# A change to a kernel

A Trainium2 kernel in raw Bass. Each change is traced through the code before it is run; then its result is given, and at the end why.

## The inputs

From the reference program:

~~~python
kernel_name = 'mk_cond_seq_d2_seqx_r2_886ad0'
~~~

The reference program's inputs, by name, type and shape:

~~~text
x: float32 [8, 512, 512]
cond_2048: float32 [8, 1024]
mask_BxS_ik0: int32 [8, 512]
mask_BxSx1_fk1: float32 [8, 512, 1]
L0_cond_norm_scale: float32 [512]
L0_cond_norm_bias: float32 [512]
L0_cond_Wq: float32 [512, 512]
L0_cond_bq: float32 [512]
L0_cond_Wk: float32 [512, 512]
L0_cond_bk: float32 [512]
L0_cond_Wv: float32 [512, 512]
L0_cond_bv: float32 [512]
L0_cond_film_emb_W: float32 [1024, 1024]
L0_cond_film_emb_b: float32 [1024]
L0_cond_film_norm_scale: float32 [512]
L0_cond_film_norm_bias: float32 [512]
L0_cond_film_out_W: float32 [512, 512]
L0_cond_film_out_b: float32 [512]
L1_cond_ln_w: float32 [512]
L1_cond_ln_b: float32 [512]
L1_cond_Wq: float32 [512, 512]
L1_cond_bq: float32 [512]
L1_cond_Wk: float32 [512, 512]
L1_cond_bk: float32 [512]
L1_cond_Wv: float32 [512, 512]
L1_cond_bv: float32 [512]
L1_cond_W_emb: float32 [1024, 1024]
L1_cond_b_emb: float32 [1024]
L1_cond_ln2_w: float32 [512]
L1_cond_ln2_b: float32 [512]
L1_cond_W_out: float32 [512, 512]
L1_cond_b_out: float32 [512]
~~~

## The kernel

This version passes the check below. Parts that the changes do not touch are left out, as marked.

~~~python
from contextlib import ExitStack
import concourse.bass as bass
from concourse import mybir
F32 = mybir.dt.float32
F32R = mybir.dt.float32r
I32 = mybir.dt.int32
ALU = mybir.AluOpType
ACT = mybir.ActivationFunctionType
AX_X = mybir.AxisListType.X
P = 128
BATCHES, SEQ, DIM, EMB = 8, 512, 512, 1024
TILES = SEQ // P
CHUNKS = DIM // P
EMB_CHUNKS = EMB // P
LAYERS = 2
HEADS = (16, 8)
ITERS = LAYERS * BATCHES
# ... lines 18 to 20 left out
Q, K, V, O = range(4)
SPLIT_ORDER = (K, V, Q, O)
FILM_PARTS = 4
FILM_COLS = 2 * DIM // FILM_PARTS
RAW_PARTS = ([("weights", 0, m) for m in (K, V, Q)] + [("film", 0, n) for n in range(FILM_PARTS)]
             + [("weights", 0, O)] + [("film", 1, n) for n in range(FILM_PARTS)]
             + [("weights", 1, m) for m in SPLIT_ORDER])
VCOLS = P + 2
BCOLS = P + 4
GROUP = 256
PARAMS = 5 * CHUNKS + 2 * CHUNKS
LN_SCALE, LN_BIAS, BK, FILM_SCALE, FILM_BIAS, FILM_EMB_BIAS = (r * CHUNKS for r in range(6))
def build_program(nc, a, out):
    with ExitStack() as ctx:
        def sb(name, shape, dt=F32):
            return ctx.enter_context(nc.sbuf_tensor(name, shape, dt))
        def sem(name):
            return ctx.enter_context(nc.semaphore(name))
        x_mid = nc.dram_tensor("x_between_layers", [BATCHES, SEQ, DIM], F32).ap()
# ... lines 40 to 44 left out
        w_high = [sb(f"w_high_{n}", [P, CHUNKS, DIM], F32R) for n in "qkvo"]
        w_low = [sb(f"w_low_{n}", [P, CHUNKS, DIM], F32R) for n in "qkvo"]
        raw = sb("raw_weights", [P, 2 * CHUNKS, DIM])
# ... lines 48 to 57 left out
        masked_in = sb("masked_in", [P, BATCHES, TILES], I32)
# ... lines 59 to 83 left out
        att_of = [sb(f"att_{n}", [P, CHUNKS, BCOLS]) for n in range(LAYERS)]
        q_rsum = sb("q_rsum", [P, TILES, HEADS[0]])
        y = sb("y", [P, TILES, DIM])
        y_stats = sb("y_stats", [P, TILES, 6])
        y_moments = sb("y_moments", [P, TILES, 2])
        y_var = sb("y_var", [P, TILES])
        y_rstd = sb("y_rstd", [P, TILES])
        gate = sb("gate", [P, 2, SEQ])
# ... lines 92 to 114 stand in the diff
        w_high_ready, w_low_ready = sem("w_high_ready"), sem("w_low_ready")
        x_tile_loaded = [sem(f"x_tile_loaded_{t}") for t in range(TILES)]
        x_loaded, x_stats_done, x_moments_done, x_scale_done, xn_ready = (
            sem("x_loaded"), sem("x_stats_done"), sem("x_moments_done"), sem("x_scale_done"), sem("xn_ready"))
        xT_psum, xT_ready, xT_high_ready, xT_low_ready = (
            sem("xT_psum"), sem("xT_ready"), sem("xT_high_ready"), sem("xT_low_ready"))
        k_psum, k_max_done, k_max_turned, k_top_step, k_shift_ready, k_shift_spread, k_shift_rows_ready, k_shifted, k_exp_ready = (
            sem("k_psum"), sem("k_max_done"), sem("k_max_turned"), sem("k_top_step"),
            sem("k_shift_ready"), sem("k_shift_spread"), sem("k_shift_rows_ready"), sem("k_shifted"), sem("k_exp_ready"))
        v_psum, v_ready, v_masks_ready = sem("v_psum"), sem("v_ready"), sem("v_masks_ready")
        q_psum, q_biased, q_max_done, q_shifted, q_exp_ready = (
            sem("q_psum"), sem("q_biased"), sem("q_max_done"), sem("q_shifted"), sem("q_exp_ready"))
        att_done, att_step, att_built, att_turned, att_ready = (
            sem("att_done"), sem("att_step"), sem("att_built"), sem("att_turned"), sem("att_ready"))
        qT_psum, qT_ready = sem("qT_psum"), sem("qT_ready")
        y_psum, q_rsum_done, y_ready, y_stats_done, y_moments_done, y_scale_done, yn_ready = (
            sem("y_psum"), sem("q_rsum_done"), sem("y_ready"), sem("y_stats_done"),
            sem("y_moments_done"), sem("y_scale_done"), sem("yn_ready"))
        yT_psum, gate_ready, g_high_ready, g_low_ready = (
            sem("yT_psum"), sem("gate_ready"), sem("g_high_ready"), sem("g_low_ready"))
        o_psum, res_loaded, res_biased, o_added, stored = (
            sem("o_psum"), sem("res_loaded"), sem("res_biased"), sem("o_added"), sem("stored"))
        last_stored = sem("last_stored")
        table_loaded = sem("table_loaded")
        minus_half_ready, head_blocks_ready = sem("minus_half_ready"), sem("head_blocks_ready")
        waits_passed = sem("waits_passed")
# ... lines 141 to 148 stand in the diff
        def run_iterations(eng, iteration, output_stage):
            for layer in range(LAYERS):
                first, last = layer * BATCHES, layer * BATCHES + BATCHES - 1
                iteration(layer, first, first > 0, True)
                with eng.Fori(first + 1, last) as i:
                    iteration(layer, i, True, True)
                iteration(layer, last, True, last + 1 < ITERS)
            output_stage(LAYERS - 1, ITERS - 1)
        def fixed(i, value):
            return isinstance(i, int) and i == value
        LAST_0, FIRST_1 = BATCHES - 1, BATCHES
        @block.sync
        def _(sp):
            def key(layer, name):
                return a[("L0_cond_", "L1_cond_")[layer] + name]
            def load_raw(n):
                kind, layer, part = RAW_PARTS[n]
                if n >= 2:
                    kind_before = RAW_PARTS[n - 2][0]
                    used = sum(p[0] == kind_before for p in RAW_PARTS[:n - 1])
                    if kind_before == "film":
                        sp.wait_ge(film_used, used)
                    else:
                        sp.wait_ge(w_low_ready, CHUNKS * used)
                slot = raw[:, n % 2 * CHUNKS:(n % 2 + 1) * CHUNKS, :]
                if kind == "film":
                    slot = slot.rearrange("p c (h n) -> p (c h) n", n=FILM_COLS)
                    weights = key(layer, ("film_emb_W", "W_emb")[layer])[:, part * FILM_COLS:(part + 1) * FILM_COLS]
                else:
                    weights = key(layer, NAMES[layer][part])
                sp.dma_start(slot, weights.rearrange("(c p) n -> p c n", p=P)).then_inc(raw_loaded[n % 2], 16)
            def load_x(i, layer):
                if layer:
                    sp.wait_ge(stored, 16 * (i - BATCHES + 1))
                sp.dma_start(x_in[:, :, :], rows(source[layer], i - BATCHES * layer)).then_inc(x_loaded, 16)
            def load_bias(layer, m, to, loaded):
                sp.dma_start(to, key(layer, BIAS_NAMES[layer][m]).partition_broadcast(P)).then_inc(loaded, 16)
            def load_params(layer):
                at = 0
                for name in PARAM_NAMES[layer]:
                    n = a[name].shape[0] // P
                    sp.dma_start(param_in[at:at + n, layer, :], a[name].rearrange("(c p) -> c p", p=P))\
                      .then_inc(params_loaded[layer], 16)
                    at += n
# ... lines 193 to 197 left out
            sp.dma_start(emb, a["cond_2048"]).then_inc(emb_loaded, 16)
# ... lines 199 to 201 left out
            sp.dma_start(v_mask[:, BATCHES:ITERS, :],
# ... lines 203 to 206 left out
            load_bias(0, O, bias_o[:, :], bias_o_loaded)
            load_raw(2)
            def iteration(layer, i, with_output, with_next):
                if fixed(i, FIRST_1):
                    load_raw(15)
                if with_next:
                    sp.wait_ge(xT_psum, CHUNKS * (i + 1))
                    load_x(i + 1, 1 if fixed(i, LAST_0) else layer)
# ... lines 215 to 217 left out
                if with_output:
                    load_residual(0 if fixed(i, FIRST_1) else layer, i - 1)
                if fixed(i, LAST_0):
                    for n in range(10, 15):
                        load_raw(n)
                    sp.wait_ge(q_biased, TILES * BATCHES)
                    load_bias(1, Q, bias_q[:, :], bias_q_loaded)
                    sp.wait_ge(att_built, BATCHES)
                    load_bias(1, V, bias_v_row, bias_v_loaded)
                if with_output:
                    store(0 if fixed(i, FIRST_1) else layer, i - 1)
                if fixed(i, FIRST_1):
                    sp.wait_ge(res_biased, TILES * BATCHES)
                    load_bias(1, O, bias_o[:, :], bias_o_loaded)
            def load_residual(layer, j):
                sp.dma_start(x_res[:, :, :], rows(source[layer], j - BATCHES * layer)).then_inc(res_loaded, 16)
            def store(layer, j):
                sp.wait_ge(o_added, TILES * (j + 1))
                sp.dma_start(rows(target[layer], j - BATCHES * layer), x_res[:, :, :]).then_inc(stored, 16)
                wait_apart(sp, stored, 16 * (j + 1))
            def output_stage(layer, j):
                load_residual(layer, j)
                for t in range(TILES):
                    sp.wait_ge(o_added, TILES * j + t + 1)
                    sp.dma_start(rows(target[layer], j - BATCHES * layer)[:, t, :], x_res[:, t, :])\
# ... lines 243 to 247 left out
        def _(pe):
            def split_product(dst, lhs_high, lhs_low, rhs_high, rhs_low, before=None):
                for c in range(CHUNKS):
                    if before is not None:
                        before(c)
                    for n, (lhs, rhs) in enumerate(((lhs_high, rhs_high), (lhs_high, rhs_low), (lhs_low, rhs_high))):
                        last = pe.matmul(dst, lhs(c), rhs[:, c, :], start=(c == 0 and n == 0),
                                         stop=(c == CHUNKS - 1 and n == 2))
                return last
            def project(dst, t, m, before=None):
                return split_product(dst, lambda c: xT_high[:, c, t * P:(t + 1) * P],
                                     lambda c: xT_low[:, c, t * P:(t + 1) * P], w_high[m], w_low[m], before)
            def weights_split(layer, n):
# ... lines 261 to 278 stand in the diff
                    pe.wait_ge(xn_ready, TILES * (i + 1))
                if c >= 2:
                    pe.wait_ge(xT_ready, CHUNKS * i + c - 1)
                elif not fixed(i, 0):
                    pe.wait_ge(qT_ready, TILES * (i - 1) + c + 3)
                for t in range(TILES):
                    mm = pe.transpose(psum_t[:, c % 2, t, :], x_in[:, t, c * P:(c + 1) * P], ident[:, :])
                mm.then_inc(xT_psum, 1)
            def turn_y(j, c):
# ... lines 288 to 293 left out
                for t in range(TILES):
                    mm = pe.transpose(psum_t[:, c % 2, t, :], y[:, t, c * P:(c + 1) * P], ident[:, :])
                mm.then_inc(yT_psum, 1)
            def out_projection(layer, j, t, alone=False):
# ... lines 298 to 305 left out
                split_product(psum_w[:, t % 2, :], lambda c: gT_high[:, c, t * P:(t + 1) * P],
                              lambda c: gT_low[:, c, t * P:(t + 1) * P], w_high[O], w_low[O],
# ... lines 308 to 313 left out
            def turn_params(layer):
                pe.wait_ge(params_loaded[layer], 16 * len(PARAM_NAMES[layer]))
                pe.transpose(psum_w[:, layer, 0:PARAMS], param_in[:, layer, :], ident[0:PARAMS, 0:PARAMS])\
                  .then_inc(params_turned, 1)
            def turn_condition():
                pe.wait_ge(emb_silu, 1)
                for c in range(EMB_CHUNKS):
                    mm = pe.transpose(psum_w[:, 1, P + c * BATCHES:P + (c + 1) * BATCHES],
# ... lines 322 to 333 stand in the diff
                    pe.wait_ge(xT_low_ready, CHUNKS * i + c + 1)
                if fixed(i, FIRST_1):
                    weights_split(1, 0)
                for t in range(TILES):
                    if not fixed(i, 0):
                        if t == 0:
                            pe.wait_ge(y_ready, TILES * (i - 1) + 3)
                        if t == 2:
                            pe.wait_ge(y_ready, TILES * i)
                    if with_output and t == 3:
                        turn_y(i - 1, 0)
                        turn_y(i - 1, 1)
                    project(psum_k[:, t, :], t, K, k_ready if t == 0 else None).then_inc(k_psum, 1)
                def v_projection(t):
# ... lines 348 to 354 stand in the diff
                if fixed(i, 0):
                    turn_params(1)
                    turn_condition()
                    pe.wait_ge(params_ready, 1)
                if with_output:
                    turn_y(i - 1, 2)
                    turn_y(i - 1, 3)
                v_projection(0)
                v_projection(1)
                pe.wait_ge(k_max_done, TILES * (i + 1))
                if with_output:
                    pe.wait_ge(gate_ready, CHUNKS * (i - 1) + 3)
                else:
                    pe.wait_ge(xT_ready, CHUNKS * i + 3)
# ... lines 369 to 388 stand in the diff
                    if t < 2:
                        pe.wait_ge(v_ready, TILES * i + t + 3)
# ... lines 391 to 398 stand in the diff
                for g in range(CHUNKS):
                    for t in range(TILES):
# ... lines 401 to 408 stand in the diff
                        mm = pe.transpose(att_turned_psum[:, g, :], att_of[layer][:, g, 0:P], ident[:, :])
                    mm.then_inc(att_turned, 1)
                def turn_q(t):
                    pe.wait_ge(q_exp_ready, TILES * i + t + 1)
# ... lines 413 to 420 stand in the diff
                            pe.wait_ge(xT_ready, CHUNKS * i + 4)
                    else:
                        pe.wait_ge(qT_ready, TILES * i + t - 1)
                    for c in range(CHUNKS):
                        mm = pe.transpose(psum_t[:, t % 2, c, :], q[:, t, c * P:(c + 1) * P], ident[:, :])
                    mm.then_inc(qT_psum, 1)
                def attend(t):
# ... lines 428 to 431 left out
                        pe.wait_ge(y_ready, TILES * i + t - 1)
                    for g in range(CHUNKS):
                        mm = pe.matmul(y_psum_of(t)[:, g, 0:BCOLS], qT[:, t, g, :], att_of[layer][:, g, :],
                                       start=True, stop=True)
                    mm.then_inc(y_psum, 1)
                out_layer = 0 if fixed(i, FIRST_1) else layer
                if with_output:
# ... lines 439 to 444 stand in the diff
                turn_q(1)
                if with_output and with_next:
# ... lines 447 to 458 stand in the diff
                if with_next:
                    turn_x(i + 1, 3)
                attend(3)
                if not with_next:
                    for t in range(1, TILES):
                        out_projection(out_layer, i - 1, t)
            run_iterations(pe, iteration, output_stage)
        @block.vector
        def _(dve):
# ... lines 468 to 477 left out
            def next_xn(i):
                dve.wait_ge(x_scale_done, 2 * (i + 1))
                dve.wait_ge(x_moments_done, TILES * (i + 1))
                for t in range(TILES):
                    dve.tensor_scalar(x_in[:, t, :], x_in[:, t, :], x_moments[:, t, 0:1], x_rstd[:, t:t + 1],
                                      ALU.subtract, ALU.mult).then_inc(xn_ready, 1)
            def split_weights(layer, n):
                m = SPLIT_ORDER[n]
                slot = RAW_PARTS.index(("weights", layer, m)) % 2
                for c in range(CHUNKS):
                    dve.wait_ge(w_high_ready, CHUNKS * (4 * layer + n) + c + 1)
                    dve.tensor_tensor(w_low[m][:, c, :], raw[:, slot * CHUNKS + c, :], w_high[m][:, c, :],
                                      ALU.subtract).then_inc(w_low_ready, 1)
# ... lines 491 to 499 left out
            def copy_params(layer):
                dve.wait_ge(params_turned, layer + 1)
                dve.tensor_copy(params[:, layer, :], psum_w[:, layer, 0:PARAMS]).then_inc(params_ready, 1)
            next_xn(0)
            copy_params(0)
            split_weights(0, 0)
            dve.wait_ge(masks_loaded, 32)
            m0, m1 = slice(0, BATCHES), slice(BATCHES, ITERS)
            dve.memset(sum_mask[:, m1, :], 1.0).then_inc(masks_step, 1)
            dve.tensor_scalar(k_mask[:, m0, :], masked_in[:, :, :], 1.0, MASKED_0,
                              ALU.is_equal, ALU.mult).then_inc(masks_step, 1)
            dve.tensor_scalar(v_mask[:, m0, :], masked_in[:, :, :], 1.0, None, ALU.not_equal).then_inc(masks_step, 1)
            dve.tensor_scalar(sum_mask[:, m0, :], masked_in[:, :, :], 1.0, None, ALU.not_equal).then_inc(masks_step, 1)
            dve.tensor_scalar(k_mask[:, m1, :], v_mask[:, m1, :], -1.0, 1.0, ALU.mult, ALU.add).then_inc(masks_step, 1)
            dve.wait_ge(masks_step, 5)
# ... lines 515 to 520 stand in the diff
                shift = film_shift[:, at, :].rearrange("p b c -> p c b")
                def param(r):
# ... lines 523 to 537 stand in the diff
                dve.wait_ge(y_moments_done, TILES * (j + 1))
                for t in range(TILES):
                    dve.tensor_scalar(y[:, t, :], y[:, t, :], y_moments[:, t, 0:1], y_rstd[:, t:t + 1],
                                      ALU.subtract, ALU.mult).then_inc(yn_ready, 1)
            def split_gate(j, c):
                dve.wait_ge(g_high_ready, CHUNKS * j + c + 1)
                dve.tensor_tensor(gT_low[:, c, :], gate[:, c % 2, :], gT_high[:, c, :], ALU.subtract)\
                   .then_inc(g_low_ready, 1)
            def add_residual(j, t):
                dve.wait_ge(o_psum, TILES * j + t + 1)
# ... lines 548 to 559 stand in the diff
                att = att_of[layer]
                if with_output:
                    normalise_y(i - 1)
                for t in range(TILES):
                    dve.wait_ge(k_psum, TILES * i + t + 1)
                    mask = k_mask[:, bass.ds(i, 1), t:t + 1].rearrange("p a t -> p (a t)")
                    if t == 0:
                        dve.tensor_scalar(k_max[:, :], psum_k[:, t, :], mask, None, ALU.add).then_inc(k_max_done, 1)
                    else:
                        dve.wait_ge(k_max_done, TILES * i + t)
                        dve.scalar_tensor_tensor(out=k_max[:, :], in0=psum_k[:, t, :], scalar=mask,
                                                 in1=k_max[:, :], op0=ALU.add, op1=ALU.max).then_inc(k_max_done, 1)
# ... lines 572 to 579 stand in the diff
                dve.wait_ge(k_max_turned, i + 1)
                dve.tensor_reduce(k_top[:, 0, :], psum_t[:, 0, :, :], AX_X, ALU.max).then_inc(k_top_step, 1)
                dve.wait_ge(k_top_step, 3 * i + 1)
                dve.tensor_tensor(k_top[:, 1, :], k_top[:, 0, :], params[:, layer, BK:BK + CHUNKS], ALU.add).then_inc(k_top_step, 1)
                dve.wait_ge(k_top_step, 3 * i + 2)
                dve.tensor_tensor(k_top[:, 2, :], params[:, layer, BK:BK + CHUNKS], k_top[:, 1, :], ALU.subtract).then_inc(k_top_step, 1)
                dve.wait_ge(k_top_step, 3 * i + 3)
# ... lines 587 to 592 stand in the diff
                       .then_inc(k_shifted, 1)
                if fixed(i, 0):
                    split_weights(0, 2)
# ... lines 596 to 601 stand in the diff
                    next_x(i + 1)
                for t in range(TILES):
                    dve.wait_ge(q_psum, TILES * i + t + 1)
                    dve.tensor_tensor(q[:, t, :], psum_w[:, t % 2, :], bias_q[:, :], ALU.add)\
                       .then_inc(q_biased, 1)
# ... lines 607 to 612 stand in the diff
                dve.tensor_copy(att_sums[:, :, :], att_psum[:, :, P:VCOLS]).then_inc(att_step, 1)
                dve.wait_ge(att_step, ATT_STEPS * i + 1)
                dve.reciprocal(att_scale[:, 0, :], att_sums[:, :, 0]).then_inc(att_step, 1)
                dve.wait_ge(att_step, ATT_STEPS * i + 2)
                dve.tensor_tensor(att_scale[:, 1, :], att_scale[:, 0, :], att_sums[:, :, 1], ALU.mult)\
                   .then_inc(att_step, 1)
                for g in range(CHUNKS):
                    dve.scalar_tensor_tensor(out=att[:, g, 0:P], in0=att_psum[:, g, 0:P],
                                             scalar=att_scale[:, 0, g:g + 1], in1=head_blocks[layer][:, :],
                                             op0=ALU.mult, op1=ALU.mult).then_inc(att_step, 1)
                dve.wait_ge(att_step, ATT_STEPS * (i + 1))
                for g in range(CHUNKS):
                    mm = dve.scalar_tensor_tensor(out=att[:, g, 0:P], in0=bias_v[:, g, :],
# ... lines 626 to 637 stand in the diff
                if fixed(i, LAST_0):
                    split_weights(1, 0)
                if with_output and with_next:
                    add_residual(i - 1, 2)
# ... lines 642 to 649 stand in the diff
                    dve.reciprocal(rsum, ps[:, :, P:P + per_group]).then_inc(q_rsum_done, 1)
                    dve.wait_ge(q_rsum_done, TILES * i + t + 1)
                    dve.tensor_tensor(
                        y[:, t, :].rearrange("p (g h e) -> p g h e", g=CHUNKS, h=per_group),
                        ps[:, :, 0:P].rearrange("p g (h e) -> p g h e", h=per_group),
                        rsum.unsqueeze(3).to_broadcast([P, CHUNKS, per_group, width]), ALU.mult).then_inc(y_ready, 1)
                    for s in range(t - 1, t + 1) if t % 2 else ():
                        dve.wait_ge(y_ready, TILES * i + s + 1)
                        dve.bn_stats(y_stats[:, s, :], y[:, s, :]).then_inc(y_stats_done, 1)
                for t in range(TILES):
# ... lines 660 to 671 stand in the diff
        @block.scalar
        def _(act):
            def split_weights(layer, n):
# ... lines 675 to 684 stand in the diff
                    if c >= 2:
                        act.wait_ge(xT_low_ready, CHUNKS * i + c - 1)
                    act.activation(xT[:, c % 2, :], psum_t[:, c % 2, :, :].rearrange("p t s -> p (t s)"),
                                   ACT.Identity, scale=params[:, layer, LN_SCALE + c:LN_SCALE + c + 1],
                                   bias=params[:, layer, LN_BIAS + c:LN_BIAS + c + 1]).then_inc(xT_ready, 1)
                    act.wait_ge(xT_ready, CHUNKS * i + c + 1)
                    act.copy(xT_high[:, c, :], xT[:, c % 2, :]).then_inc(xT_high_ready, 1)
# ... lines 692 to 695 left out
            split_weights(0, 0)
            act.wait_ge(params_ready, 1)
            scale_x(0, 0)
            act.wait_ge(emb_loaded, 16)
            act.activation(emb, emb, ACT.Silu).then_inc(emb_silu, 1)
            split_weights(0, 1)
            split_weights(0, 2)
            def activate(j, c):
# ... lines 704 to 707 left out
                act.activation(gate[:, c % 2, :], psum_t[:, c % 2, :, :].rearrange("p t s -> p (t s)"), ACT.Silu,
                               scale=film_scale[:, cond, c:c + 1].rearrange("p a c -> p (a c)"),
                               bias=film_shift[:, cond, c:c + 1].rearrange("p a c -> p (a c)")).then_inc(gate_ready, 1)
                act.wait_ge(gate_ready, CHUNKS * j + c + 1)
                act.copy(gT_high[:, c, :], gate[:, c % 2, :]).then_inc(g_high_ready, 1)
            def output_stage(layer, j):
                for c in range(CHUNKS):
                    activate(j, c)
            def iteration(layer, i, with_output, with_next):
# ... lines 717 to 722 stand in the diff
                                   ACT.Copy, scale=v_mask[:, bass.ds(i, 1), t:t + 1].rearrange("p a t -> p (a t)"))\
# ... lines 724 to 731 stand in the diff
                mask_v(TILES - 1)
                for t in range(TILES):
                    act.wait_ge(k_shifted, TILES * i + t + 1)
# ... lines 735 to 749 stand in the diff
                preload_silu()
# ... lines 751 to 756 stand in the diff
            run_iterations(act, iteration, output_stage)
        @block.gpsimd
        def _(pool):
            def scale_of(moments, var, rstd, count, done, i):
                wait_apart(pool, count, TILES * (i + 1))
                pool.tensor_scalar(var[:, :], moments[:, :, 1], EPS, None, ALU.add).then_inc(done, 1)
                pool.wait_ge(done, 2 * i + 1)
                pool.tensor_tensor(rstd[:, :], var[:, :], minus_half[:, :], ALU.pow).then_inc(done, 1)
            def split_x(i):
                for c in range(CHUNKS):
                    pool.wait_ge(xT_high_ready, CHUNKS * i + c + 1)
                    pool.tensor_tensor(xT_low[:, c, :], xT[:, c % 2, :], xT_high[:, c, :], ALU.subtract)\
# ... lines 769 to 777 left out
            for layer in range(LAYERS):
                width = DIM // HEADS[layer]
                steps = [(head_blocks[layer][:, :], 0.0), (att_of[layer][:, :, :], 0.0)]
                for h in range(P // width):
                    at = slice(h * width, (h + 1) * width)
                    steps += [(att_of[layer][at, :, P + h:P + h + 1], 1.0), (head_blocks[layer][at, at], 1.0)]
                for piece, value in steps:
# ... lines 785 to 790 left out
            def bias_residual(j):
                pool.wait_ge(res_loaded, 16 * (j + 1))
                for t in range(TILES):
                    pool.tensor_tensor(x_res[:, t, :], x_res[:, t, :], bias_o[:, :], ALU.add)\
# ... lines 795 to 797 left out
            def iteration(layer, i, with_output, with_next):
# ... lines 799 to 805 left out
                if with_next:
                    scale_of(x_moments, x_var, x_rstd, x_moments_done, x_scale_done, i + 1)
                if with_output:
                    bias_residual(i - 1)
                for t in range(TILES):
                    pool.wait_ge(q_max_done, TILES * i + t + 1)
                    rows_q = q[:, t, :].rearrange("p (h e) -> p h e", e=width)
                    pool.tensor_tensor(rows_q, rows_q, q_max[:, t, 0:HEADS[layer]].unsqueeze(2)
                                       .to_broadcast([P, HEADS[layer], width]), ALU.subtract).then_inc(q_shifted, 1)
                if with_next:
# ... lines 816 to 820 left out
NAMES = ({Q: "Wq", K: "Wk", V: "Wv", O: "film_out_W"}, {Q: "Wq", K: "Wk", V: "Wv", O: "W_out"})
BIAS_NAMES = ({Q: "bq", K: "bk", V: "bv", O: "film_out_b"}, {Q: "bq", K: "bk", V: "bv", O: "b_out"})
# ... lines 823 to 827 left out
def kernel(**inputs):
# ... lines 829 to 838 left out
    out = nc.dram_tensor("out_x", (BATCHES, SEQ, DIM), F32, kind="ExternalOutput").ap()
# ... lines 840 to 842 left out
~~~

## The check

Each version is built for the chip and then run in the instruction-level simulator with its race detector on. The run must end, and the outputs must be finite and agree with the reference within bounds. A version can fail by a data race, a semaphore race, a deadlock, NaN or inf, wrong values, a read of memory that it has not written, or a refusal by the build. The simulator fills memory that was never written with NaN and refuses most reads of bytes that still belong to an earlier tile. The race detector takes semaphore waits and drains, with what follows from them, as order. Queue order serves between TensorE's matmuls and transposes, except in the row-tile case below; on another engine it does not order a compute instruction's write after an earlier compute instruction's read, whatever the distance. It also counts as data races, when nothing orders them, two engines on one PSUM bank and 32-partition quadrant, reads included; two matmuls from different row tiles of one tiling mode into one bank and quadrant; and two Pool instructions in which different Q7 cores both read or both write the same 16 partitions, the cores being counted from each operand's start partition. A wait on an engine's compute instruction covers its earlier compute instructions. Most reads of SBUF or PSUM bytes last written under another tensor's name are refused, padding included.

## Change 1, to the kernel above

~~~diff
--- before.py
+++ after.py
@@ -92,23 +92,25 @@
         gT_high = sb("gT_high", [P, CHUNKS, SEQ], F32R)
         gT_low = sb("gT_low", [P, CHUNKS, SEQ], F32R)
         emb = gate[0:BATCHES, :, :].rearrange("p a n -> p (a n)")
-        embT = sb("embT", [P, EMB_CHUNKS, BATCHES])
+        emb_parts = sb("emb_parts", [P, EMB_CHUNKS, 2 * BATCHES], F32R)
+        film_sums = sb("film_sums", [P, 2 * CHUNKS, BATCHES])
         psum_t = ctx.enter_context(nc.psum_tensor("psum_t", [P, 2, CHUNKS, P], F32))
         psum_w = ctx.enter_context(nc.psum_tensor("psum_w", [P, 2, DIM], F32))
         psum_k = ctx.enter_context(nc.psum_tensor("psum_k", [P, TILES, DIM], F32))
         quads = psum_k[:, :, :].rearrange("p a (b n) -> p (a b) n", n=GROUP)
         att_turned_psum = psum_k[:, 0, :].rearrange("p (g n) -> p g n", n=P)
         att_psum = quads[:, 0:CHUNKS, :]
-        film_psum = psum_t[:, 1, 0, 0:2 * CHUNKS * BATCHES].rearrange("p (c b) -> p c b", b=BATCHES)
+        film_psum = psum_t[:, 1, :, :].rearrange("p a (c b) -> p (a c) b", b=2 * BATCHES)[:, 0:2 * CHUNKS, :]
         def y_psum_of(t):
             at = CHUNKS * (t % 2)
             return quads[:, at:at + CHUNKS, :]
         params_loaded = [sem("params_loaded_0"), sem("params_loaded_1")]
         params_turned, params_ready = sem("params_turned"), sem("params_ready")
         masks_loaded, consts_step, masks_step = sem("masks_loaded"), sem("consts_step"), sem("masks_step")
-        emb_loaded, emb_silu, emb_turned, embT_ready = (
-            sem("emb_loaded"), sem("emb_silu"), sem("emb_turned"), sem("embT_ready"))
-        film_used, film_step = sem("film_used"), sem("film_step")
+        emb_loaded, emb_silu, emb_turned, emb_parts_ready = (
+            sem("emb_loaded"), sem("emb_silu"), sem("emb_turned"), sem("emb_parts_ready"))
+        film_high_ready, film_low_ready, film_used, film_step = (
+            sem("film_high_ready"), sem("film_low_ready"), sem("film_used"), sem("film_step"))
         raw_loaded = [sem("raw_loaded_0"), sem("raw_loaded_1")]
         bias_q_loaded, bias_v_loaded, bias_v_ready, bias_o_loaded = (
             sem("bias_q_loaded"), sem("bias_v_loaded"), sem("bias_v_ready"), sem("bias_o_loaded"))
@@ -141,8 +143,12 @@
         MASK_STEPS = 6
         HEAD_BLOCK_PIECES = sum(2 + 2 * (h // CHUNKS) for h in HEADS)
         ATT_STEPS = 3 + CHUNKS
-        FILM_STEPS = 5
+        FILM_STEPS = 6
         block = ctx.enter_context(nc.Block())
+        def film_slot(layer, part):
+            n = RAW_PARTS.index(("film", layer, part))
+            return raw[:, n % 2 * CHUNKS:(n % 2 + 1) * CHUNKS, :], raw_loaded[n % 2], 16 * (n // 2 + 1)
+        FILM_AT = (O, K)
         def wait_apart(eng, semaphore, value):
             eng.wait_ge(semaphore, value)
             eng.sem_inc(waits_passed, 1)
@@ -261,18 +267,23 @@
                 pe.wait_ge(w_high_ready, CHUNKS * (4 * layer + n + 1))
                 pe.wait_ge(w_low_ready, CHUNKS * (4 * layer + n + 1))
             def film_part(layer, part):
-                n = RAW_PARTS.index(("film", layer, part))
-                weights = raw[:, n % 2 * CHUNKS:(n % 2 + 1) * CHUNKS, :].rearrange("p c (h n) -> p (c h) n", n=FILM_COLS)
-                pe.wait_ge(raw_loaded[n % 2], 16 * (n // 2 + 1))
+                pe.wait_ge(film_low_ready, CHUNKS * (FILM_PARTS * layer + part + 1))
                 if part == 0:
                     if layer:
                         pe.wait_ge(gate_ready, CHUNKS * LAST_0)
                     else:
                         pe.wait_ge(xT_ready, CHUNKS)
+                    pe.wait_ge(emb_parts_ready, 2)
+                high, low = (w[FILM_AT[layer]][:, :, :].rearrange("p c (h n) -> p (c h) n", n=FILM_COLS)
+                             for w in (w_high, w_low))
                 for m in range(FILM_COLS // P):
+                    at = part * (FILM_COLS // P) + m
                     for c in range(EMB_CHUNKS):
-                        mm = pe.matmul(film_psum[:, part * (FILM_COLS // P) + m, :], weights[:, c, m * P:(m + 1) * P],
-                                       embT[:, c, :], start=(c == 0), stop=(c == EMB_CHUNKS - 1))
+                        pe.matmul(film_psum[:, at, :], high[:, c, m * P:(m + 1) * P], emb_parts[:, c, :],
+                                  start=(c == 0), stop=(c == EMB_CHUNKS - 1), skip_group_check=True)
+                        mm = pe.matmul(film_psum[:, at, 0:BATCHES], low[:, c, m * P:(m + 1) * P],
+                                       emb_parts[:, c, 0:BATCHES], start=False, stop=(c == EMB_CHUNKS - 1),
+                                       skip_group_check=True)
                 mm.then_inc(film_used, 1)
             def turn_x(i, c):
                 if c == 0:
@@ -322,12 +333,13 @@
                                       emb[:, c * P:(c + 1) * P], ident[0:BATCHES, 0:BATCHES])
                 mm.then_inc(emb_turned, 1)
             pe.wait_ge(consts_step, 3)
+            turn_params(0)
             turn_x(0, 0)
             turn_x(0, 1)
-            turn_params(0)
             turn_x(0, 2)
             turn_x(0, 3)
             def iteration(layer, i, with_output, with_next):
+                with_film, layer_film = fixed(i, 0) or fixed(i, LAST_0), int(fixed(i, LAST_0))
                 def k_ready(c):
                     if fixed(i, 0):
                         pe.wait_ge(w_low_ready, c + 1)
@@ -348,7 +360,7 @@
                     if t >= 2:
                         pe.wait_ge(v_ready, TILES * i + t - 1)
                     elif t == 1 and fixed(i, 0):
-                        pe.wait_ge(embT_ready, 1)
+                        pe.wait_ge(emb_parts_ready, 2)
                     project(psum_w[:, t % 2, :], t, V).then_inc(v_psum, 1)
                 if fixed(i, layer * BATCHES):
                     weights_split(layer, 1)
@@ -369,20 +381,14 @@
                 for c in range(CHUNKS):
                     mm = pe.transpose(psum_t[:, 0, c, :], k_max[:, c * P:(c + 1) * P], ident[:, :])
                 mm.then_inc(k_max_turned, 1)
-                if fixed(i, LAST_0):
-                    film_part(1, 0)
-                    film_part(1, 1)
                 v_projection(2)
                 pe.wait_ge(k_shift_ready, i + 1)
                 pe.matmul(psum_t[:, 0, :, :].rearrange("p c n -> p (c n)"), ones[:, :],
                           k_shift[:, :, :].rearrange("p c n -> p (c n)"), start=True, stop=True)\
                   .then_inc(k_shift_spread, 1)
                 v_projection(3)
-                if fixed(i, LAST_0):
-                    film_part(1, 2)
-                    film_part(1, 3)
-                if fixed(i, 0):
-                    film_part(0, 0)
+                if with_film:
+                    film_part(layer_film, 0)
                 if fixed(i, layer * BATCHES):
                     weights_split(layer, 2)
                 for t in range(TILES):
@@ -391,8 +397,8 @@
                     else:
                         pe.wait_ge(q_biased, TILES * i + t - 1)
                     project(psum_w[:, t % 2, :], t, Q).then_inc(q_psum, 1)
-                    if fixed(i, 0) and t % 2:
-                        film_part(0, 1 + t // 2)
+                    if with_film and t == 2:
+                        film_part(layer_film, 1)
                 pe.wait_ge(k_exp_ready, TILES * (i + 1))
                 pe.wait_ge(v_ready, TILES * (i + 1))
                 pe.wait_ge(v_masks_ready, 2 * (i + 1))
@@ -401,8 +407,8 @@
                         mm = pe.matmul(att_psum[:, g, 0:VCOLS], k_exp[:, t, g * P:(g + 1) * P], v[:, t, g, :],
                                        start=(t == 0), stop=(t == TILES - 1))
                 mm.then_inc(att_done, 1)
-                if fixed(i, 0):
-                    film_part(0, 3)
+                if with_film:
+                    film_part(layer_film, 2)
                 def turn_att():
                     pe.wait_ge(att_built, i + 1)
                     for g in range(CHUNKS):
@@ -413,8 +419,8 @@
                     if t == 0:
                         pe.wait_ge(k_shift_rows_ready, i + 1)
                     elif t == 1:
-                        if fixed(i, 0) or fixed(i, LAST_0):
-                            pe.wait_ge(film_step, FILM_STEPS * (2 if i else 1))
+                        if with_film:
+                            pe.wait_ge(film_step, FILM_STEPS * layer_film + 1)
                         elif with_output:
                             pe.wait_ge(gate_ready, CHUNKS * i)
                         else:
@@ -439,6 +445,8 @@
                     out_projection(out_layer, i - 1, 0)
                     if with_next:
                         out_projection(out_layer, i - 1, 1)
+                if with_film:
+                    film_part(layer_film, 3)
                 if layer == 0:
                     turn_att()
                 turn_q(0)
@@ -447,12 +455,15 @@
                     out_projection(out_layer, i - 1, 2)
                 turn_q(2)
                 turn_q(3)
+                if with_next and not with_output:
+                    turn_x(i + 1, 0)
+                    turn_x(i + 1, 1)
                 attend(0)
                 attend(1)
                 if with_next:
-                    turn_x(i + 1, 0)
-                    turn_x(i + 1, 1)
                     if with_output:
+                        turn_x(i + 1, 0)
+                        turn_x(i + 1, 1)
                         out_projection(out_layer, i - 1, 3)
                     turn_x(i + 1, 2)
                 attend(2)
@@ -515,6 +526,14 @@
             dve.tensor_scalar(k_mask[:, m1, :], k_mask[:, m1, :], MASKED_1, None, ALU.mult).then_inc(masks_step, 1)
             dve.wait_ge(masks_step, MASK_STEPS)
             split_weights(0, 1)
+            def split_film(layer, part):
+                slot = film_slot(layer, part)[0]
+                for c in range(CHUNKS):
+                    done = CHUNKS * (FILM_PARTS * layer + part) + c + 1
+                    dve.wait_ge(film_high_ready, done)
+                    dve.tensor_tensor(w_low[FILM_AT[layer]][:, c, :], slot[:, c, :], w_high[FILM_AT[layer]][:, c, :],
+                                      ALU.subtract)\
+                       .then_inc(film_low_ready, 1)
             def film(layer):
                 at = slice(layer * BATCHES, (layer + 1) * BATCHES)
                 scale = film_scale[:, at, :].rearrange("p b c -> p c b")
@@ -523,15 +542,18 @@
                     return params[:, layer, r:r + CHUNKS].unsqueeze(2).to_broadcast([P, CHUNKS, BATCHES])
                 steps = FILM_STEPS * layer
                 dve.wait_ge(film_used, FILM_PARTS * (layer + 1))
-                dve.tensor_tensor(scale, film_psum[:, 0:CHUNKS, :], param(FILM_EMB_BIAS), ALU.add).then_inc(film_step, 1)
+                dve.tensor_reduce(film_sums[:, :, :], film_psum.rearrange("p c (h b) -> p c b h", h=2), AX_X, ALU.add)\
+                   .then_inc(film_step, 1)
                 dve.wait_ge(film_step, steps + 1)
+                dve.tensor_tensor(scale, film_sums[:, 0:CHUNKS, :], param(FILM_EMB_BIAS), ALU.add).then_inc(film_step, 1)
+                dve.wait_ge(film_step, steps + 2)
                 dve.scalar_tensor_tensor(out=shift, in0=scale, scalar=1.0, in1=param(FILM_BIAS),
                                          op0=ALU.add, op1=ALU.mult).then_inc(film_step, 1)
-                dve.wait_ge(film_step, steps + 2)
+                dve.wait_ge(film_step, steps + 3)
                 dve.scalar_tensor_tensor(out=scale, in0=scale, scalar=1.0, in1=param(FILM_SCALE),
                                          op0=ALU.add, op1=ALU.mult).then_inc(film_step, 1)
-                dve.tensor_tensor(shift, shift, film_psum[:, CHUNKS:2 * CHUNKS, :], ALU.add).then_inc(film_step, 1)
-                dve.wait_ge(film_step, steps + 4)
+                dve.tensor_tensor(shift, shift, film_sums[:, CHUNKS:2 * CHUNKS, :], ALU.add).then_inc(film_step, 1)
+                dve.wait_ge(film_step, steps + 5)
                 dve.tensor_tensor(shift, shift, param(FILM_EMB_BIAS + CHUNKS), ALU.add).then_inc(film_step, 1)
             def normalise_y(j):
                 dve.wait_ge(y_scale_done, 2 * (j + 1))
@@ -548,12 +570,12 @@
                 dve.wait_ge(res_biased, TILES * j + t + 1)
                 dve.tensor_tensor(x_res[:, t, :], x_res[:, t, :], psum_w[:, t % 2, :], ALU.add).then_inc(o_added, 1)
             def output_stage(layer, j):
-                normalise_y(j)
                 for c in range(CHUNKS):
                     split_gate(j, c)
                 for t in range(TILES):
                     add_residual(j, t)
             def iteration(layer, i, with_output, with_next):
+                with_film, layer_film = fixed(i, 0) or fixed(i, LAST_0), int(fixed(i, LAST_0))
                 heads = HEADS[layer]
                 per_group = heads // CHUNKS
                 width = DIM // heads
@@ -572,8 +594,11 @@
                 if fixed(i, 0):
                     dve.wait_ge(emb_turned, 1)
                     copy_params(1)
-                    dve.tensor_copy(embT[:, :, :].rearrange("p c b -> p (c b)"),
-                                    psum_w[:, 1, P:P + EMB_CHUNKS * BATCHES]).then_inc(embT_ready, 1)
+                    condition = psum_w[:, 1, P:P + EMB_CHUNKS * BATCHES].rearrange("p (c b) -> p c b", b=BATCHES)
+                    dve.tensor_copy(emb_parts[:, :, 0:BATCHES], condition).then_inc(emb_parts_ready, 1)
+                    dve.wait_ge(emb_parts_ready, 1)
+                    dve.tensor_tensor(emb_parts[:, :, BATCHES:2 * BATCHES], condition, emb_parts[:, :, 0:BATCHES],
+                                      ALU.subtract).then_inc(emb_parts_ready, 1)
                 if with_output:
                     for c in range(CHUNKS):
                         split_gate(i - 1, c)
@@ -587,6 +612,8 @@
                 dve.tensor_tensor(k_shift[:, :, :], ident[:, :].unsqueeze(1).to_broadcast([P, CHUNKS, P]),
                                   k_top[:, 2, :].unsqueeze(2).to_broadcast([P, CHUNKS, P]), ALU.mult)\
                    .then_inc(k_shift_ready, 1)
+                if with_film:
+                    split_film(layer_film, 0)
                 dve.wait_ge(k_shift_rows_ready, i + 1)
                 for t in range(TILES):
                     dve.tensor_tensor(k_exp[:, t, :], psum_k[:, t, :], k_shift_rows[:, :], ALU.add)\
@@ -596,6 +623,7 @@
                     v_bias_blocks(0)
                     dve.wait_ge(bias_q_loaded, 16)
                 if fixed(i, FIRST_1):
+                    split_weights(1, 2)
                     v_bias_blocks(1)
                     dve.wait_ge(bias_q_loaded, 32)
                 if with_next:
@@ -607,6 +635,10 @@
                     dve.wait_ge(q_biased, TILES * i + t + 1)
                     dve.tensor_reduce(q_max[:, t, 0:heads], q[:, t, :].rearrange("p (h e) -> p h e", e=width),
                                       AX_X, ALU.max).then_inc(q_max_done, 1)
+                    if with_film and t == 0:
+                        split_film(layer_film, 1)
+                if with_film:
+                    split_film(layer_film, 2)
                 if with_next:
                     next_xn(i + 1)
                 dve.wait_ge(att_done, i + 1)
@@ -626,12 +658,14 @@
                                                   scalar=att_scale[:, 1, g:g + 1], in1=att[:, g, 0:P],
                                                   op0=ALU.mult, op1=ALU.add)
                 mm.then_inc(att_ready if layer else att_built, 1)
-                if fixed(i, 0) or fixed(i, LAST_0):
-                    film(1 if i else 0)
                 if with_output:
                     add_residual(i - 1, 0)
-                    if with_next:
-                        add_residual(i - 1, 1)
+                if with_film:
+                    split_film(layer_film, 3)
+                if with_output and with_next:
+                    add_residual(i - 1, 1)
+                if with_film:
+                    film(layer_film)
                 if layer == 0:
                     dve.wait_ge(att_turned, i + 1)
                     dve.tensor_copy(att[:, :, 0:P], att_turned_psum).then_inc(att_ready, 1)
@@ -642,8 +676,6 @@
                 for t in range(TILES):
                     if t == 2 and with_output and with_next:
                         add_residual(i - 1, 3)
-                        if fixed(i, LAST_0):
-                            split_weights(1, 1)
                     ps = y_psum_of(t)
                     rsum = q_rsum[:, t, 0:heads].rearrange("p (g h) -> p g h", g=CHUNKS)
                     dve.wait_ge(y_psum, TILES * i + t + 1)
@@ -660,12 +692,14 @@
                     wait_apart(dve, y_stats_done, TILES * i + t + 1)
                     dve.bn_aggr(y_moments[:, t, :], y_stats[:, t, :]).then_inc(y_moments_done, 1)
                 if not with_next:
-                    for t in range(1, TILES):
-                        add_residual(i - 1, t)
+                    add_residual(i - 1, 1)
+                    normalise_y(i)
+                    add_residual(i - 1, 2)
+                    add_residual(i - 1, 3)
                 if fixed(i, 0):
                     split_weights(0, 3)
                 if fixed(i, LAST_0):
-                    split_weights(1, 2)
+                    split_weights(1, 1)
                 if fixed(i, FIRST_1):
                     split_weights(1, 3)
             run_iterations(dve, iteration, output_stage)
@@ -675,10 +709,20 @@
                 m = SPLIT_ORDER[n]
                 at = RAW_PARTS.index(("weights", layer, m))
                 act.wait_ge(raw_loaded[at % 2], 16 * (at // 2 + 1))
+                if m == FILM_AT[layer]:
+                    act.wait_ge(film_used, FILM_PARTS * (layer + 1))
                 if layer:
                     act.wait_ge({K: k_psum, V: v_psum, Q: q_psum, O: o_psum}[m], TILES * BATCHES)
                 for c in range(CHUNKS):
                     act.copy(w_high[m][:, c, :], raw[:, at % 2 * CHUNKS + c, :]).then_inc(w_high_ready, 1)
+            def split_film(layer, part):
+                slot, loaded, count = film_slot(layer, part)
+                act.wait_ge(loaded, count)
+                before = FILM_PARTS * layer + part
+                if before:
+                    act.wait_ge(film_used, before)
+                for c in range(CHUNKS):
+                    act.copy(w_high[FILM_AT[layer]][:, c, :], slot[:, c, :]).then_inc(film_high_ready, 1)
             def scale_x(i, layer):
                 for c in range(CHUNKS):
                     act.wait_ge(xT_psum, CHUNKS * i + c + 1)
@@ -717,6 +761,7 @@
                 if with_output:
                     for c in range(CHUNKS):
                         activate(i - 1, c)
+                with_film, layer_film = fixed(i, 0) or fixed(i, LAST_0), int(fixed(i, LAST_0))
                 def mask_v(t):
                     act.wait_ge(v_psum, TILES * i + t + 1)
                     act.activation(v[:, t, :, 0:P], psum_w[:, t % 2, :].rearrange("p (g n) -> p g n", g=CHUNKS),
@@ -724,8 +769,11 @@
                        .then_inc(v_ready, 1)
                 if fixed(i, 0):
                     act.wait_ge(masks_step, MASK_STEPS)
-                for t in range(TILES - 1):
-                    mask_v(t)
+                mask_v(0)
+                if with_film:
+                    split_film(layer_film, 0)
+                mask_v(1)
+                mask_v(2)
                 act.wait_ge(k_shift_spread, i + 1)
                 act.copy(k_shift_rows[:, :], psum_t[:, 0, :, :].rearrange("p c n -> p (c n)"))\
                    .then_inc(k_shift_rows_ready, 1)
@@ -735,15 +783,20 @@
                     act.activation(k_exp[:, t, :], k_exp[:, t, :], ACT.Exp,
                                    bias=k_mask[:, bass.ds(i, 1), t:t + 1].rearrange("p a t -> p (a t)"))\
                        .then_inc(k_exp_ready, 1)
+                if with_film:
+                    split_film(layer_film, 1)
                 for t in range(TILES):
                     act.wait_ge(q_shifted, TILES * i + t + 1)
                     act.activation(q[:, t, :], q[:, t, :], ACT.Exp).then_inc(q_exp_ready, 1)
-                if fixed(i, LAST_0):
-                    split_weights(1, 0)
-                    split_weights(1, 1)
+                    if with_film and t == 2:
+                        split_film(layer_film, 2)
+                if with_film:
+                    split_film(layer_film, 3)
                 for t in range(TILES):
                     act.wait_ge(qT_psum, TILES * i + t + 1)
                     act.copy(qT[:, t, :, :], psum_t[:, t % 2, :, :]).then_inc(qT_ready, 1)
+                    if fixed(i, LAST_0) and t == 1:
+                        split_weights(1, 0)
                 if with_next:
                     scale_x(i + 1, 1 if fixed(i, LAST_0) else layer)
                 act.wait_ge(table_loaded, i + 2)
@@ -751,6 +804,7 @@
                 if fixed(i, 0):
                     split_weights(0, 3)
                 if fixed(i, LAST_0):
+                    split_weights(1, 1)
                     split_weights(1, 2)
                 if fixed(i, FIRST_1):
                     split_weights(1, 3)
~~~

### Trace

1. Hunks in order.
- Buffers: `embT` becomes F32R `emb_parts` [128, 8, 16]; `film_sums` [128, 8, 8] is new; `film_psum` becomes 8 blocks of 16 columns in `psum_t` half 1. New semaphores are `emb_parts_ready`, `film_high_ready` and `film_low_ready`.
- `FILM_STEPS` becomes 6. `film_slot` and `FILM_AT = (O, K)` are added.
- PE: film matmuls read `w_high`/`w_low[FILM_AT]`; `turn_params(0)` moves earlier; film parts move; the `turn_q(1)` wait becomes `6*layer+1`; `turn_x(1,0)` and `turn_x(1,1)` move before `attend(0)`.
- DVE: `split_film`, a reduce in `film`, two condition ops, moved residual adds, `normalise_y(15)` inside the last iteration, and `split_weights(1,1)` and `(1,2)` later.
- ACT: `split_film`, a `film_used` wait in `split_weights`, and moved layer-1 splits.

2. Raw parts. The indices are K0, V1, Q2, film0 3 to 6, O 7, film1 8 to 11, then K, V, Q, O of layer 1 at 12 to 15. Is a slot reloaded while ACT or DVE still reads it? `load_raw(5)` waits `film_used` 1. That follows PE's `film_low_ready` 4, DVE's `film_high_ready` 4 and ACT's `raw_loaded[1]` 32. Both readers of the slot are covered. `load_raw(10)` waits 5, 11 waits 6, 12 waits 7 and 13 waits 8, with the same chain. Only one load per slot semaphore is in flight, so the counts stay exact.

3. Borrowed weights, layer 0. `w_high[O]` and `w_low[O]` hold film parts in iteration 0, which has no out projection. Part p > 0 on ACT waits `film_used` p, so PE has read both halves and DVE has read the old high half. DVE's low write follows `film_high_ready`. The O split has `if m == FILM_AT[layer]: act.wait_ge(film_used, FILM_PARTS * (layer + 1))`, value 4. Closed.

4. Borrowed weights, layer 1. `split_film(1, 0)` writes `w_high[K]` at i = 7 with no `k_psum` wait. Can K projections still be reading? It follows `mask_v(0)`, which waits `v_psum` 29. PE issues `v_projection(0)` after all four K projections, and a wait on an engine's compute instruction covers its earlier compute instructions. DVE's `w_low[K]` write inherits this through `film_high_ready` 17. K of layer 1 is written only after `film_used` 8. Closed.

5. PSUM accumulation. For each `at`, c = 0 has the high matmul with start=True on 16 columns, then the low one with start=False on columns 0:8. The Trainium skill's PSUM page says that the first flag clears bits over the whole bank and quadrants, but not data. Earlier `at` groups are complete by then, so losing their bits is harmless. The low matmul finds its bits set and adds. All M = 128 rows are written. Between parts PE writes `psum_k` and `psum_w`, so no foreign start lands in this bank in the middle of a group. The interleaving in the bank closes.

6. Film bank ownership. `psum_t[:, 1]` is 512 fp32, one bank. Part 0 waits `xT_ready` 4, or `gate_ready` 28 at i = 7 (activations of j = 0 to 6), so ACT's last read is over. The next writer is `turn_q(1)`, which waits `film_step` 1 or 7, the reduce's increment. `turn_q(0)`, the k_max turn and the spread use half 0. After the reduce DVE reads only `film_sums`. No collision remains.

7. Film arithmetic. Block columns 0:8 hold high*high + low*high and 8:16 hold high*low. `"p c (h b) -> p c b h"` with h = 2 sums columns b and 8+b, giving [128, 8, 8]. The scale is columns 0:4 and the shift 4:8, as before. Steps: reduce 1, scale 2, shift 3, scale 4, shift 5, shift 6. The waits 1, 2, 3 and 5 precede every dependent read or rewrite. Layer 1 rewrites `film_sums` after DVE has waited on step 5, so the write after read is ordered. The `activate` wait is in left-out lines.

8. Condition. `turn_condition` writes `psum_w[:, 1, 128:192]`. DVE copies high, waits `emb_parts_ready` 1, then subtracts with one PSUM input and one SBUF input, which the vector engine accepts. `v_projection(1)` at i = 0 waits 2, which also covers `copy_params(1)`. `film_part` waits 2 in each part 0. Weight views `"p c (h n) -> p (c h) n"` with n = 256 give 8 chunks, matching the slot's old view. Both matmul operands are F32R. Growth is 512 bytes per partition; the total cannot be formed.

9. Deadlock at i = 0. ACT: `mask_v(0)`, film split 0, masks 1 and 2. Raw 3 needs `w_low_ready` 8, reached before the iterations. DVE increments `k_shift_ready` before it blocks in `split_film(0)`. PE's spread then lets ACT copy the rows. Raw 4 needs `w_low_ready` 12, from `split_weights(0, 2)`, which precedes the q loop where `split_film(0, 1)` stands. ACT's part 1 needs `film_used` 1; PE issues part 0 before Q. Part 2: ACT waits `film_used` 2. PE's part 1 follows Q tile 2, which needs only `q_biased` 1, and DVE's low split follows q tile 0. Part 3: ACT waits `film_used` 3, PE's part 2 after attention; DVE splits it before `film`. PE's part 3 precedes `turn_att`. No cycle. The line issuing loads 3 to 9 is left out.

10. Deadlock at i = 7. DVE runs `add_residual(6,0)`, film split 3, `add_residual(6,1)`, `film(1)`; PE runs out projections 0 and 1, then part 3. The split precedes the add of tile 1, and the waits of neither need the other. ACT's `split_weights(1,0)` waits `film_used` 8 and raw 12, which needs `film_used` 7. It stands after qT tile 1, whose turn needs `film_step` 7. DVE's split(1,0) follows `film(1)` and precedes `add_residual(6,2)`; PE's projection 2 does not feed ACT's split. SP stops at `load_raw(14)` for `w_low_ready` 20, then reaches `store(6)`. Nobody upstream needs that store. The chain ends.

11. Later layer-1 splits. ACT does V, Q at the end of i = 7 and DVE only V, reaching `w_low_ready` 24. SP's `load_raw(15)` at i = 8 waits 24. PE's V waits 24 too. Q needs 28: DVE's `split_weights(1,2)` follows the k shifts of i = 8, which do not depend on Q. The old Q and V readers are ordered by ACT's `q_psum` and `v_psum` 32 waits and then `w_high_ready`. Counts stay in the order K, V, Q, O.

12. Moved turns. At i = 0 `turn_x(1,0)` waits `xn_ready` 8 and `qT_ready` 3, and c = 1 waits 4. `turn_q(2)` and `turn_q(3)` are already issued, and `next_xn(1)` precedes DVE's `att_done` wait. `turn_params(0)` needs only prologue loads and `ident`, which `consts_step` 3 covers; its bank is protected by `params_ready` 1 before `v_projection(0)`.

13. Is `normalise_y(15)` before `add_residual(14,2)` a cycle? It needs `y_scale_done` 32 from Pool. If Pool first waited for residual 15, whose load follows `store(14)`, it would be one. The call for y scaling is in left-out lines, so its position is unproved. The printed `bias_residual(i - 1)` concerns residual 14 and completes earlier. `y_moments_done` 64 is incremented just above the moved call. No printed line makes a cycle.

14. Weighing. No fault was found. The riskiest new access is ACT's overwrite of `w_high[K]` at i = 7, closed by `act.wait_ge(v_psum, TILES * i + t + 1)` in `mask_v(0)`. The residual risks are the unseen Pool placement and film activation wait, and an unseen builder rule for narrow F32R matmuls. The forecast is a pass.

Verdict before the run: it passes the check (chance of passing: 84 in 100).

### Result

The version passed the check.

## Why change 1 passed

A near version was refused by the build:

~~~text
AssertionError: ran out of SBUF while allocating tensor film_low (dt.float32r[128, 8, 256]); need 8192B, have 1472B (base=227872, top=229344)
  line 892, in kernel: build_program(nc, aps, out)
  line 97, in build_program: film_low = sb("film_low", [P, EMB_CHUNKS, FILM_COLS], F32R)
  line 36, in sb: return ctx.enter_context(nc.sbuf_tensor(name, shape, dt))
~~~

From that version to this one:

~~~diff
--- before.py
+++ after.py
@@ -94,6 +94,4 @@
         emb = gate[0:BATCHES, :, :].rearrange("p a n -> p (a n)")
         emb_parts = sb("emb_parts", [P, EMB_CHUNKS, 2 * BATCHES], F32R)
-        film_high = sb("film_high", [P, EMB_CHUNKS, FILM_COLS], F32R)
-        film_low = sb("film_low", [P, EMB_CHUNKS, FILM_COLS], F32R)
         film_sums = sb("film_sums", [P, 2 * CHUNKS, BATCHES])
         psum_t = ctx.enter_context(nc.psum_tensor("psum_t", [P, 2, CHUNKS, P], F32))
@@ -151,6 +149,5 @@
             n = RAW_PARTS.index(("film", layer, part))
             return raw[:, n % 2 * CHUNKS:(n % 2 + 1) * CHUNKS, :], raw_loaded[n % 2], 16 * (n // 2 + 1)
-        film_low_rows = film_low[:, :, :].rearrange("p (c h) n -> p c (h n)", h=2)
-        film_high_rows = film_high[:, :, :].rearrange("p (c h) n -> p c (h n)", h=2)
+        FILM_AT = (O, K)
         def wait_apart(eng, semaphore, value):
             eng.wait_ge(semaphore, value)
@@ -278,10 +275,12 @@
                         pe.wait_ge(xT_ready, CHUNKS)
                     pe.wait_ge(emb_parts_ready, 2)
+                high, low = (w[FILM_AT[layer]][:, :, :].rearrange("p c (h n) -> p (c h) n", n=FILM_COLS)
+                             for w in (w_high, w_low))
                 for m in range(FILM_COLS // P):
                     at = part * (FILM_COLS // P) + m
                     for c in range(EMB_CHUNKS):
-                        pe.matmul(film_psum[:, at, :], film_high[:, c, m * P:(m + 1) * P], emb_parts[:, c, :],
+                        pe.matmul(film_psum[:, at, :], high[:, c, m * P:(m + 1) * P], emb_parts[:, c, :],
                                   start=(c == 0), stop=(c == EMB_CHUNKS - 1), skip_group_check=True)
-                        mm = pe.matmul(film_psum[:, at, 0:BATCHES], film_low[:, c, m * P:(m + 1) * P],
+                        mm = pe.matmul(film_psum[:, at, 0:BATCHES], low[:, c, m * P:(m + 1) * P],
                                        emb_parts[:, c, 0:BATCHES], start=False, stop=(c == EMB_CHUNKS - 1),
                                        skip_group_check=True)
@@ -533,5 +532,6 @@
                     done = CHUNKS * (FILM_PARTS * layer + part) + c + 1
                     dve.wait_ge(film_high_ready, done)
-                    dve.tensor_tensor(film_low_rows[:, c, :], slot[:, c, :], film_high_rows[:, c, :], ALU.subtract)\
+                    dve.tensor_tensor(w_low[FILM_AT[layer]][:, c, :], slot[:, c, :], w_high[FILM_AT[layer]][:, c, :],
+                                      ALU.subtract)\
                        .then_inc(film_low_ready, 1)
             def film(layer):
@@ -710,4 +710,6 @@
                 at = RAW_PARTS.index(("weights", layer, m))
                 act.wait_ge(raw_loaded[at % 2], 16 * (at // 2 + 1))
+                if m == FILM_AT[layer]:
+                    act.wait_ge(film_used, FILM_PARTS * (layer + 1))
                 if layer:
                     act.wait_ge({K: k_psum, V: v_psum, Q: q_psum, O: o_psum}[m], TILES * BATCHES)
@@ -721,5 +723,5 @@
                     act.wait_ge(film_used, before)
                 for c in range(CHUNKS):
-                    act.copy(film_high_rows[:, c, :], slot[:, c, :]).then_inc(film_high_ready, 1)
+                    act.copy(w_high[FILM_AT[layer]][:, c, :], slot[:, c, :]).then_inc(film_high_ready, 1)
             def scale_x(i, layer):
                 for c in range(CHUNKS):
~~~

The film split needs somewhere to put its high and low halves, and there are two ways to get this wrong: no space, or borrowed bytes still in use. The near version's message settles the first. `film_high` and `film_low`, [128, 8, 256] at 4 bytes, take 8192 B each per partition. `film_low` found 1472 B, from 227872 to 229344, after `film_high` was placed. Without the pair the base is 219680, so 9664 B are free against 16384 B wanted. This version allocates only `film_sums` there, 256 B, which leaves 9408 B.

`FILM_AT = (O, K)` borrows resident weights instead. Layer 0 uses O in iteration 0, which has no out projection. Layer 1 uses K at i = 7: ACT's `split_film` stands after `mask_v(0)`, whose wait is `v_psum` 29. PE issues that V projection after the four K projections, and the check lets a wait cover earlier instructions. The real weights are written there only after `act.wait_ge(film_used, FILM_PARTS * (layer + 1))`, 4 and then 8. DVE's low halves follow ACT through `film_high_ready` and `w_high_ready`.

The deciding space rule comes from the message; the reuse order comes from the code. The effect of dropping the `film_used` wait is not run.

On a chip. No chip run of this version is shown, and a pass in the simulator leaves that open.

The trace in hindsight. The forecast was right. Steps 3 and 4 decided it: the borrowed O and K buffers are free when film parts enter and are refilled only after `film_used` 4 and 8. Step 8 left the space total open; the pass shows that it fits, and the near message now gives 9408 B free after `film_sums`. Step 9 rested partly on the left-out line that issues loads 3 to 9, step 7 on the left-out wait in `activate`, and step 13 on Pool's unseen y scaling. The pass closes these for the check, together with step 14's doubt about narrow F32R matmuls. The trace named no fault.

To carry over. When a change stores temporary data in resident weight buffers to save SBUF, check that the first overwrite follows the last matmul reading the old weights, and that the reload waits for the last matmul reading the temporary data. Where separate buffers are proposed instead, add up their bytes per partition.
